# A change to a kernel

A Trainium2 kernel in Tile for eight cores. Each change is traced through the code before it is run; then its result is given, and at the end why.

## The kernel

This version passes the check below.

~~~python
import math
import numpy as np
import concourse.bass as bass
from concourse import mybir
from concourse.libnrt import PhysicalAddress, get_dma_mask_from_physical, logical_to_physical_core_id
F32, F16, BF, U32 = mybir.dt.float32, mybir.dt.float16, mybir.dt.bfloat16, mybir.dt.uint32
A = mybir.AluOpType
AF = mybir.ActivationFunctionType
X = mybir.AxisListType.X
EIGHT = ("core_a", "core_b", "hbm")
def input_shard_spec():
    return {
        "L0_attn_x": (("core_a", "core_b"), None, None),
        "L0_attn_W_dt": (None, "hbm"),
        "L0_attn_b_dt": ("hbm",),
        "L0_attn_A_log": ("hbm", None),
        "L0_attn_D": ("hbm",),
        "L0_ffn_wq": (None, EIGHT),
        "L0_ffn_bq": (EIGHT,),
        "L0_ffn_wk": (None, EIGHT),
        "L0_ffn_bk": (EIGHT,),
        "L0_ffn_wv": (None, EIGHT),
        "L0_ffn_bv": (EIGHT,),
    }
C_I, C_Z, C_IOTA, C_IOTB, C_TCOL, C_BAT = 0, 128, 376, 440, 504, 508
C_END = 516
CH = [(0, 128), (128, 256), (384, 128)]
def _const16():
    p = np.arange(128)
    c = np.zeros((128, C_END), np.float32)
    c[:, C_I:C_I + 128] = np.eye(128)
    c[p, C_Z + 120 + p // 16] = 1.0
    c[:, C_IOTA:C_IOTA + 64] = np.arange(64)[None, :]
    c[:, C_IOTB:C_IOTB + 64] = 511 - 2 * np.arange(64)[None, :]
    c[:, C_TCOL:C_TCOL + 4] = p[:, None] + 128 * np.arange(4)[None, :]
    c[:, C_BAT:C_BAT + 8] = 512 * (np.arange(8) // 2)[None, :]
    return c.astype(np.float16)
def _trig():
    inv = 1.0 / 10000.0 ** (np.arange(0, 128, 2, dtype=np.float32) / np.float32(128))
    ang = np.arange(512, dtype=np.float32)[:, None] * inv.astype(np.float32)
    return np.concatenate([np.cos(ang), np.cos(ang), np.sin(ang), np.sin(ang)], -1).astype(np.float16)
def kernel(tc, ins, outs):
    nc = tc.nc
    ve, sc, pe, gp, sp = nc.vector, nc.scalar, nc.tensor, nc.gpsimd, nc.sync
    out = outs[0][:, :, :].flatten_outer_dims()
    W = {k: ins[k][tuple(slice(None) for _ in ins[k].shape)] for k in ins}
    cst_d = nc.inline_tensor(_const16(), name="cst16")
    eye_d = nc.inline_tensor(np.eye(128, dtype=np.float32), name="eye32")
    trig_d = nc.inline_tensor(_trig(), name="trig16")
    ENG = mybir.EngineType
    with (
        tc.sbuf_pool(name="w", bufs=1) as wp,
        tc.sbuf_pool(name="t", bufs=2) as tp,
        tc.psum_pool(name="ps", bufs=1) as pp,
    ):
        def psum(tag, bufs):
            return pp.tile([128, 512], F32, tag=tag, bufs=bufs, name=f"ps_{tag}")
        def psA():
            return psum("A", 2)
        def psB():
            return psum("B", 4)
        def psO():
            return psum("O", 1)
        def T(shape, dt, name):
            return wp.tile(list(shape), dt, name=name)
        yall = [T([128, 8, n_], F16, f"yall{c}") for c, (_, n_) in enumerate(CH[:2])]
        yp = T([128, 128], F16, "yp")
        ball = [T([128, 8, 128 if n_ == 128 else 256], BF, f"ball{c}") for c, (_, n_) in enumerate(CH)]
        xg = T([128, 8, 130], F16, "xg")
        aall = T([128, 8, 64], BF, "aall")
        fall = T([128, 2, 256], BF, "fall")
        xn = T([128, 4, 256], BF, "xn")
        cw = T([128, 2, 1024], BF, "cw")
        cst = T([128, C_END], F16, "cst")
        win = T([128, 2, 512], BF, "win")
        wx = T([128, 2, 160], BF, "wx")
        wdt = T([128, 128], BF, "wdt")
        wout = T([128, 2, 256], BF, "wout")
        rowsL = T([32, 128], BF, "rowsL")
        alog = T([128, 16], BF, "alog")
        cbr = T([1, 256], BF, "cbr")
        bdr = T([1, 128], BF, "bdr")
        bvr = T([1, 128], BF, "bvr")
        dbc = T([128, 128], BF, "dbc")
        I32 = T([128, 128], F32, "I32")
        wrb = T([128, 256], BF, "wrb")
        zz = T([128, 256], F16, "zz")
        ve.memset(zz[:], 0.0)
        onesr = T([1, 256], F16, "onesr")
        ve.memset(onesr[:], 1.0)
        ve.memset(rowsL[:], 0.0)
        cwv = W["L0_attn_conv_w"].rearrange("(h o) i k -> h o (i k)", h=2)
        xv = W["L0_attn_x"][0].rearrange("(i p) c -> p i c", p=128)
        winv = W["L0_attn_W_in"].rearrange("(h p) c -> p h c", p=128)
        sp.dma_start(out=cst[:, 0:C_I + 128], in_=cst_d[:, 0:C_I + 128])
        sc.dma_start(out=cw[:, 0, :], in_=cwv[0])
        sp.dma_start(out=xn[:, 0, :], in_=xv[:, 0, :])
        sp.dma_start(out=win[:, :, 0:256], in_=winv[:, :, 0:256])
        sc.dma_start(out=cw[:, 1, :], in_=cwv[1])
        sc.preload_act_table_set("natural_log_exp_and_others")
        gp.dma_start(out=alog[:], in_=W["L0_attn_A_log"][:, :])
        gp.dma_start(out=cbr[:], in_=W["L0_attn_conv_b"][None, :])
        gp.dma_start(out=bdr[:], in_=W["L0_attn_b_dt"][None, :])
        sp.dma_start(out=wx[:], in_=W["L0_attn_W_x"].rearrange("(h p) c -> p h c", p=128))
        sp.dma_start(out=xn[:, 1:3, :], in_=xv[:, 1:3, :])
        sp.dma_start(out=wdt[:], in_=W["L0_attn_W_dt"][:, :])
        sp.dma_start(out=cst[:, C_I + 128:], in_=cst_d[:, C_I + 128:])
        sp.dma_start(out=dbc[:], in_=W["L0_attn_D"][None, :].to_broadcast([128, 128]))
        sp.dma_start(out=xn[:, 3, :], in_=xv[:, 3, :])
        sp.dma_start(out=win[:, :, 256:512], in_=winv[:, :, 256:512])
        sp.dma_start(out=wout[:], in_=W["L0_attn_W_out"].rearrange("(h p) c -> p h c", p=128))
        sp.dma_start(out=I32[:], in_=eye_d[:])
        sp.dma_start(out=wrb[:], in_=W["L0_ffn_w_router"][None, :].to_broadcast([128, 256]))
        row_src = [("L0_ffn_bq", 2), ("L0_ffn_bk", 1), ("L0_ffn_ln1_w", 2), ("L0_ffn_ln2_w", 2), ("L0_ffn_w_router", 2)]
        r0 = {}
        n = 0
        for name, k in row_src:
            r0[name] = n
            sp.dma_start(out=rowsL[n:n + k, :], in_=W[name].rearrange("(k c) -> k c", c=128))
            n += k
        sp.dma_start(out=bvr[:], in_=W["L0_ffn_bv"][None, :])
        G = T([128, 4, 512], F16, "G")
        sp.dma_start(out=G[:, :, 256:512], in_=trig_d.rearrange("(i p) c -> p i c", p=128))
        wqk = T([128, 2, 3, 128], BF, "wqk")
        wv_ = T([128, 2, 128], BF, "wv_")
        wo = T([128, 16, 256], BF, "wo")
        wg = T([128, 2, 1024], BF, "wg")
        wu = T([128, 2, 1024], BF, "wu")
        wd = T([128, 8, 256], BF, "wd")
        sp.dma_start(out=wqk[:, :, 0:2, :], in_=W["L0_ffn_wq"].rearrange("(h p) (a c) -> p h a c", p=128, a=2))
        sp.dma_start(out=wqk[:, :, 2, :], in_=W["L0_ffn_wk"].rearrange("(h p) c -> p h c", p=128))
        sp.dma_start(out=wv_[:], in_=W["L0_ffn_wv"].rearrange("(h p) c -> p h c", p=128))
        sp.dma_start(out=wo[:], in_=W["L0_ffn_wo"].rearrange("(j p) c -> p j c", p=128))
        sp.dma_start(out=wg[:], in_=W["L0_ffn_w_gate"].rearrange("(h p) c -> p h c", p=128))
        sp.dma_start(out=wu[:], in_=W["L0_ffn_w_up"].rearrange("(h p) c -> p h c", p=128))
        sp.dma_start(out=wd[:], in_=W["L0_ffn_w_down"].rearrange("(j p) c -> p j c", p=128))
        I16 = cst[:, C_I:C_I + 128]
        pid_v = ve.partition_id()
        half_v = ve.snap(pid_v % 2)
        pid_p = pe.partition_id()
        half_p = pe.snap(pid_p % 2)
        oth_p = pe.snap(1 - pid_p % 2)
        bat_p = pe.snap((pid_p // 2) * 2)
        half_g = gp.snap(gp.partition_id() % 2)
        def const(v, name):
            t = T([128, 1], F32, name)
            gp.memset(t[:], v)
            return t
        eps5 = const(1e-5, "eps5")
        eps6 = const(1e-6, "eps6")
        epsr = const(1e-11, "epsr")
        epsb = const(2.5e-11, "epsb")
        ones16 = T([128, 128], F16, "ones16")
        gp.memset(ones16[:], 1.0)
        gp.memset(yp[:], 0.0)
        gp.memset(fall[:], 0.0)
        cT = T([128, 2, 4, 256], F16, "cT")
        cwr = cw[:].rearrange("p h (i k) -> p h i k", k=4)
        E16 = T([128, 2048], F16, "E16")
        EA = T([128, 2, 2048], BF, "EA")
        a32 = T([128, 16], F32, "a32")
        ah = T([128, 2, 16], BF, "ah")
        wxB = T([128, 2, 2, 128], F16, "wxB")
        diagD = T([128, 128], F16, "diagD")
        xT = T([128, 2, 512], BF, "xT")
        xcp = T([128, 2, 516], F16, "xcp")
        gp.memset(xcp[:, :, 0:3], 0.0)
        u = T([128, 2, 512], F16, "u")
        BC = T([128, 2, 512], F16, "BC")
        delta = T([128, 512], F16, "delta")
        du = T([128, 512], F16, "du")
        sr = T([128, 512], F16, "sr")
        dAr = {k: [T([128, k, 512 // k + 2], F32, f"dA{k}_{j}") for j in range(3)] for k in (2, 4)}
        bur = {k: [T([128, k, 512 // k + 2], F16, f"bu{k}_{j}") for j in range(3)] for k in (2, 4)}
        HH = [T([128, 16, n_ + 2], F16, f"HH{c}") for c, (_, n_) in enumerate(CH)]
        st = T([128, 4, 6], F32, "st")
        mv = T([128, 4, 2], F32, "mv")
        ow = T([128, 4], F32, "ow")
        lv = T([128, 3, 4], F32, "lv")
        dl = T([128, 2, 4], F32, "dl")
        rstd = T([128, 4], F32, "rstd")
        rc = T([128, 2, 4], F32, "rc")
        nb = T([128, 4], F32, "nb")
        score = T([128, 4], F32, "score")
        wrf = T([128, 256], F32, "wrf")
        sw = T([128, 1], F32, "sw")
        X1 = T([128, 4, 256], F16, "X1")
        vecs = T([128, 32], F32, "vecs")
        vrot = T([128, 32], F32, "vrot")
        wrot = T([128, 2, 3, 128], BF, "wrot")
        rrot = T([32, 128], BF, "rrot")
        wrc = T([128, 2], F16, "wrc")
        iot = T([128, 2, 32], F16, "iot")
        iot4 = T([128, 4, 32], F16, "iot4")
        cnt = T([128, 4, 2], F32, "cnt")
        scale = 1.0 / math.sqrt(128.0)
        scr = T([128, 4], F16, "scr")
        def vec(name, k=0):
            j = r0[name] + k
            return vecs[:, j:j + 1]
        def v2(ap, n):
            return ap[:, 0:2 * n].rearrange("p (h t) -> p h t", h=2)
        def evict(eng, dst, src):
            if eng is sc:
                sc.activation(dst, src, AF.Copy)
            else:
                ve.tensor_copy(dst, src)
        def warm(k, n):
            ps = psB()
            for _ in range(k):
                pe.matmul(ps[:, 0:n], zz[:, 0:128], zz[:, 0:n], start=True, stop=True)
        def conv_weights(oh):
            for ih in range(2):
                ps = psB()
                for k in range(4):
                    pe.matmul(ps[:, k * 128:(k + 1) * 128], cwr[:, oh, ih * 128:(ih + 1) * 128, k], I16, start=True, stop=True)
                evict(sc if ih == 0 else ve, cT[:, ih, :, oh * 128:(oh + 1) * 128], ps[:].rearrange("p (k o) -> p k o", k=4))
        def f1(c, eng):
            t0, n = CH[c]
            ps = psA()
            for h in range(2):
                for i in range(n // 128):
                    pe.matmul(ps[:, h * n + i * 128:h * n + (i + 1) * 128], xn[:, t0 // 128 + i, h * 128:(h + 1) * 128], I16, start=True, stop=True)
            evict(eng, xT[:, :, t0:t0 + n], v2(ps, n))
        def f2(c):
            t0, n = CH[c]
            ps = psA()
            for o in range(2):
                for h in range(2):
                    pe.matmul(ps[:, o * n:(o + 1) * n], win[:, h, o * 128:(o + 1) * 128], xT[:, h, t0:t0 + n], start=(h == 0), stop=(h == 1))
            return lambda eng: evict(eng, xcp[:, :, 3 + t0:3 + t0 + n], v2(ps, n))
        def conv_mms(c, ps):
            t0, n = CH[c]
            for o in range(2):
                first = True
                for h in range(2):
                    for k in range(4):
                        pe.matmul(ps[:, o * n:(o + 1) * n], cT[:, h, k, o * 128:(o + 1) * 128], xcp[:, h, t0 + k:t0 + k + n], start=first, stop=False)
                        first = False
                        yield
                pe.matmul(ps[:, o * n:(o + 1) * n], cbr[:, o * 128:(o + 1) * 128], onesr[:, 0:n], start=False, stop=True)
                yield
        def run(gen, k=99):
            for _ in range(k):
                if next(gen, 1):
                    return
        def silu_a(ps, w, tag):
            e = tp.tile([128, w], F32, tag=tag, name=tag)
            sc.activation(e[:], ps[:, 0:w], AF.Exp, scale=-1.0)
            sc.activation(e[:], e[:], AF.Ln, bias=1.0)
            sc.activation(e[:], e[:], AF.Exp, scale=-1.0)
            return e
        def f3u(c, ps, e):
            t0, n = CH[c]
            ve.tensor_tensor(u[:, :, t0:t0 + n], v2(ps, n), v2(e, n), A.mult)
        def f4(c, eng):
            t0, n = CH[c]
            sl = slice(t0, t0 + n)
            ps, pb = psA(), psA()
            for h in range(2):
                pe.matmul(ps[:, 0:n], wx[:, h, 0:128], u[:, h, sl], start=(h == 0), stop=(h == 1))
            dt = tp.tile([128, 256], F16, tag="dt", name="dt")
            evict(eng, dt[:, 0:n], ps[:, 0:n])
            for z in range(2):
                for h in range(2):
                    pe.matmul(pb[:, z * n:(z + 1) * n], wxB[:, h, z, :], u[:, h, sl], start=(h == 0), stop=(h == 1))
            def wdt_mm():
                pe.matmul(ps[:, 256:256 + n], wdt[:], dt[:, 0:n], start=True, stop=False)
                pe.matmul(ps[:, 256:256 + n], bdr[:], onesr[:, 0:n], start=False, stop=True)
            p = tp.tile([128, 256], F32, tag="p", name="p")
            def softplus():
                sc.activation(p[:, 0:n], ps[:, 256:256 + n], AF.Exp)
                sc.activation(p[:, 0:n], p[:, 0:n], AF.Ln, bias=1.0)
            def bc():
                sc.activation(BC[:, :, sl], v2(pb, n), AF.Copy)
            def fin():
                ve.scalar_tensor_tensor(delta[:, sl], p[:, 0:n], 20.0, ps[:, 256:256 + n], A.min, A.max)
                ve.tensor_tensor(du[:, sl], delta[:, sl], u[:, bass.ds(half_v, 1), sl].rearrange("p a t -> p (a t)"), A.mult)
            return wdt_mm, softplus, bc, fin
        def gate(t0, n):
            sl = slice(t0, t0 + n)
            ps = psA()
            for h in range(2):
                pe.matmul(ps[:, 0:n], win[:, h, bass.ds(half_p * 128 + 256, 128)], xT[:, h, sl], start=(h == 0), stop=(h == 1))
            e = silu_a(ps, n, f"eg{n}")
            return lambda: ve.tensor_tensor(sr[:, sl], ps[:, 0:n], e[:], A.mult)
        ybank = psum("Y", 1)
        units = []
        for c, (_, n_) in enumerate(CH):
            units += [(c, g, 512 // n_) for g in range(0, 16, 512 // n_)]
        first = {c: min(i for i, w in enumerate(units) if w[0] == c) for c in range(3)}
        pdu = {}
        dub_ = {}
        hcs = {}
        def ring(i):
            c, g0, k = units[i]
            return dAr[k][i % 3], bur[k][i % 3]
        def bcast(i):
            c, g0, k = units[i]
            t0, n = CH[c]
            sl = slice(t0, t0 + n)
            pd, pu = psB(), psB()
            pdu[i] = (pd, pu)
            for j in range(k):
                g = g0 + j
                pe.matmul(pu[:, j * n:(j + 1) * n], E16[:, g * 128:(g + 1) * 128], du[:, sl], start=True, stop=True)
            for j in range(k):
                g = g0 + j
                for z in range(2):
                    pe.matmul(pd[:, j * n:(j + 1) * n], EA[:, z, g * 128:(g + 1) * 128], delta[:, sl], start=(z == 0), stop=(z == 1))
        def act(i):
            c, g0, k = units[i]
            pd, pu = pdu[i]
            dA, bu_ = ring(i)
            dub = tp.tile([128, 512], F16, tag="dub", bufs=3, name="dub")
            dub_[i] = dub
            sc.activation(dub[:], pu[:], AF.Copy)
            sc.activation(dA[:, :, 2:], pd[:].rearrange("p (j t) -> p j t", j=k), AF.Exp)
        def bu(i, eng=None):
            c, g0, k = units[i]
            t0, n = CH[c]
            (eng or ve).tensor_tensor(ring(i)[1][:, :, 2:], dub_[i][:].rearrange("p (j t) -> p j t", j=k),
                                      BC[:, 0:1, t0:t0 + n].to_broadcast([128, k, n]), A.mult)
        def carry(i):
            c, g0, k = units[i]
            if c:
                gp.tensor_copy(ring(i)[1][:, :, 1], HH[c - 1][:, g0:g0 + k, CH[c - 1][1] + 1])
        def scan(i):
            c, g0, k = units[i]
            f = lambda ap: ap.rearrange("p j t -> p (j t)")
            dA, bu_ = ring(i)
            ve.tensor_tensor_scan(f(HH[c][:, g0:g0 + k, :]), f(dA[:]), f(bu_[:]), 0.0, A.mult, A.add)
        def hc(i, eng=None):
            c, g0, k = units[i]
            t0, n = CH[c]
            h = tp.tile([128, 512], F16, tag="hc", bufs=5, name="hc")
            hcs[i] = h
            (eng or gp).tensor_tensor(h[:].rearrange("p (j t) -> p j t", j=k), HH[c][:, g0:g0 + k, 2:],
                                      BC[:, 1:2, t0:t0 + n].to_broadcast([128, k, n]), A.mult)
        def nsum(i):
            c, g0, k = units[i]
            t0, n = CH[c]
            y = ybank[:, t0:t0 + n]
            if g0 == 0:
                pe.matmul(y, diagD[:], u[:, bass.ds(half_p, 1), t0:t0 + n].rearrange("p a t -> p (a t)"), start=True, stop=False)
            for j in range(k):
                g = g0 + j
                pe.matmul(y, cst[:, C_Z + 120 - 8 * g:C_Z + 248 - 8 * g], hcs[i][:, j * n:(j + 1) * n], start=False, stop=(g == 15))
        def step(i, hc_eng=None, lag=3):
            if i + 1 < len(units) and units[i + 1][0] == units[i][0]:
                bcast(i + 1)
                act(i + 1)
                bu(i + 1)
                carry(i + 1)
            if i - lag >= 0:
                nsum(i - lag)
            scan(i)
            hc(i, hc_eng)
        def begin(c):
            i = first[c]
            bcast(i)
            act(i)
            bu(i)
            carry(i)
        def late_prep():
            gp.tensor_scalar(wrf[:], wrb[:], 1.0, 0.0, A.mult, A.add)
            ve.reduce_sum(sw[:], wrb[:], axis=X)
            gp.tensor_scalar(sw[:], sw[:], 1.0 / 256, None, A.mult)
            gp.tensor_scalar(wrf[:], wrf[:], sw[:], 1.0, A.subtract, A.mult)
            gp.tensor_scalar(rrot[:, 0:64], rowsL[:, 64:128], -1.0, 1.0, A.mult, A.mult)
            gp.tensor_copy(rrot[:, 64:128], rowsL[:, 0:64])
            ps = psA()
            pe.matmul(ps[:, 0:32], rowsL[:], I16[0:32, 0:32], start=True, stop=True)
            pe.matmul(ps[:, 32:64], rrot[:], I16[0:32, 0:32], start=True, stop=True)
            sc.activation(vecs[:], ps[:, 0:32], AF.Copy)
            sc.activation(vrot[:], ps[:, 32:64], AF.Copy)
            j = r0["L0_ffn_bq"]
            gp.tensor_scalar(vecs[:, j:j + 2], vecs[:, j:j + 2], scale, None, A.mult)
            gp.tensor_scalar(vrot[:, j:j + 2], vrot[:, j:j + 2], scale, None, A.mult)
            gp.tensor_copy(wrc[:], vecs[:, r0["L0_ffn_w_router"]:r0["L0_ffn_w_router"] + 2])
            for z in range(2):
                gp.tensor_copy(iot[:, z, :], cst[:, bass.ds(half_g * 32 + (C_IOTB if z else C_IOTA), 32)])
            for t in range(4):
                gp.tensor_copy(iot4[:, t, :], iot[:, 0 if t in (0, 3) else 1, :])
        def late_prep2():
            gp.tensor_scalar(wrot[:, :, :, 0:64], wqk[:, :, :, 64:128], -1.0, 1.0, A.mult, A.mult)
            gp.tensor_copy(wrot[:, :, :, 64:128], wqk[:, :, :, 0:64])
        shared = [yall[0][:], yall[1][:], yp[:], ball[0][:], ball[1][:], ball[2][:], xg[:], aall[:], fall[:]]
        with tc.collective(replica_groups=[list(range(8))], sems=9, shared_outs=shared) as cc, \
                tc.manual_schedule(engines={ENG.PE, ENG.DVE, ENG.Activation, ENG.Pool}):
            S = cc.sems
            def p2p(body):
                for arm in tc.SwitchCoreId([ENG.Pool], n=256):
                    r = arm.logical % 8
                    par = arm.node_id_4 & 1
                    def send(dst, src, to, sem):
                        pd = logical_to_physical_core_id(arm.logical - r + to, par, trn_type="TRN2")
                        pa = PhysicalAddress.from_phys(pd)
                        cc.remote_dma(dst, src, remote_sem=sem, pid=pa.pnc, routing_id=pa.rid,
                                      dma_engine_mask=get_dma_mask_from_physical(arm.pa.phys, pd))
                    def inc(frm):
                        ps_ = logical_to_physical_core_id(arm.logical - r + frm, par, trn_type="TRN2")
                        return bin(get_dma_mask_from_physical(ps_, arm.pa.phys)).count("1")
                    body(r, send, inc)
            def make_yg(c):
                t0, n = CH[c]
                yg = T([128, n], F16, f"yg{c}")
                ve.tensor_tensor(yg[:], ybank[:, t0:t0 + n], sr[:, t0:t0 + n], A.mult)
                return yg
            def send_y(c):
                yg = make_yg(c)
                i = cc.remote_dma_broadcast_einops(yall[c][:], yg[:], remote_sem=S[c], repeat="R p f -> S p R f")
                cc.wait_inc(S[c], i, acquire=[yall[c][:]])
            pso = {}
            def post_pre(c):
                t0, n = CH[c]
                nt = n // 128
                tt = t0 // 128
                ps = psO() if c < 2 else psA()
                pso[c] = ps
                pe.matmul(ps[:, 0:nt * 256], I16, xn[:, tt:tt + nt, :].rearrange("p i f -> p (i f)"), start=True, stop=False)
                for i in range(nt):
                    o = ps[:, i * 256:(i + 1) * 256]
                    pe.matmul(o, onesr[:, 0:128], cbr[:], start=False, stop=False)
                    for h in range(2):
                        for k in range(4):
                            b = t0 + i * 128 + k
                            pe.matmul(o, xcp[:, h, b:b + 128], cT[:, h, k, :], start=False, stop=False)
            def post_y(c):
                t0, n = CH[c]
                nt = n // 128
                for i in range(nt):
                    o = pso[c][:, i * 256:(i + 1) * 256]
                    for h in range(2):
                        pe.matmul(o, yall[c][:, bass.ds(bat_p + h, 1), i * 128:(i + 1) * 128].rearrange("p a t -> p (a t)"),
                                  wout[:, h, :], start=False, stop=(h == 1 and i == nt - 1))
            def tiles(c):
                t0, n = CH[c]
                return [(t0 // 128 + i, pso[c][:, i * 256:(i + 1) * 256]) for i in range(n // 128)]
            def cols(c):
                t0, n = CH[c]
                return slice(t0 // 128, (t0 + n) // 128)
            def post_stats(c):
                cs = cols(c)
                junk = tp.tile([128, 256], F32, tag="junk", name="junk")
                for t, o in tiles(c):
                    ve.bn_stats(st[:, t, :], o)
                for t, o in tiles(c):
                    ve.bn_aggr(mv[:, t, :], st[:, t, :])
                sc.activation(lv[:, 0, cs], mv[:, cs, 1], AF.Ln, bias=eps5[:])
                sc.activation(rstd[:, cs], lv[:, 0, cs], AF.Exp, scale=-0.5)
                for t, o in tiles(c):
                    ve.tensor_tensor_reduce(out=junk[:], in0=o, in1=wrf[:], op0=A.mult, op1=A.add,
                                            accum_out=ow[:, t:t + 1], scale=1.0, scalar=0.0)
                ve.tensor_tensor(score[:, cs], ow[:, cs], rstd[:, cs], A.mult)
                ve.scalar_tensor_tensor(nb[:, cs], mv[:, cs, 0], -1.0, rstd[:, cs], A.mult, A.mult)
            def post_rows(c):
                cs = cols(c)
                sc.activation(lv[:, 1, cs], mv[:, cs, 1], AF.Ln, scale=1.0 + 1e-6, bias=epsr[:])
                sc.activation(lv[:, 2, cs], mv[:, cs, 1], AF.Ln, scale=1.0 + 2.5e-6, bias=epsb[:])
                for t, o in tiles(c):
                    sc.activation(X1[:, t, :], o, AF.Identity, scale=rstd[:, t:t + 1], bias=nb[:, t:t + 1])
                gp.tensor_tensor(dl[:, :, cs], lv[:, 1:3, cs], lv[:, 0:1, cs].to_broadcast([128, 2, cs.stop - cs.start]), A.subtract)
                sc.activation(rc[:, :, cs], dl[:, :, cs], AF.Exp, scale=-0.5)
                for t, o in tiles(c):
                    gp.tensor_scalar(G[:, t, 0:256], X1[:, t, :], rc[:, 0, t:t + 1], 1.0, A.mult, A.mult)
            def post_base(c):
                base = tp.tile([128, 2, 256], BF, tag="base", name="base")
                for i, (t, o) in enumerate(tiles(c)):
                    gp.tensor_scalar(base[:, i, :], X1[:, t, :], rc[:, 1, t:t + 1], 1.0, A.mult, A.mult)
                if CH[c][1] == 128:
                    mineb = tp.tile([128, 128], BF, tag="minebh", name="minebh")
                    gp.tensor_copy(mineb[:], base[:, 0, bass.ds(half_g * 128, 128)])
                else:
                    mineb = tp.tile([128, 256], BF, tag="mineb", name="mineb")
                    gp.tensor_copy(mineb[:], base[:, bass.ds(half_g, 1), :].rearrange("p a f -> p (a f)"))
                t0, n = CH[c]
                i = cc.remote_dma_broadcast_einops(ball[c][:], mineb[:], remote_sem=S[2 + c], repeat="R p f -> S p R f")
                cc.wait_inc(S[2 + c], i, acquire=[ball[c][:]])
                ov = out.rearrange("(b t) f -> t b f", b=4)
                if n == 128:
                    sp.dma_start(out=ov[t0:t0 + 128], in_=ball[c][:].rearrange("p (b h) f -> p b (h f)", b=4))
                else:
                    for h in range(2):
                        sp.dma_start(out=ov[t0 + h * 128:t0 + (h + 1) * 128], in_=ball[c][:].rearrange("p (b h) f -> p h b f", b=4)[:, h])
            warm(13, 256)
            psw = psB()
            pe.matmul(psw[:, 0:1], zz[:, 0:128], zz[:, bass.ds(half_p, 1)], start=True, stop=True)
            ve.tensor_copy(scr[:, 0:1], zz[:, bass.ds(half_v, 1)])
            gp.tensor_copy(scr[:, 1:2], zz[:, bass.ds(half_g, 1)])
            for k in (2, 4):
                for j in range(3):
                    gp.memset(dAr[k][j][:, :, 0:2], 0.0)
                    gp.memset(bur[k][j][:, :, 0:2], 0.0)
            sc.activation(a32[:], alog[:], AF.Exp)
            f1(0, ve)
            ve.tensor_scalar(a32[:], a32[:], 1e30, -1.0, A.min, A.mult)
            ve.tensor_copy(ah[:, 0, :], a32[:])
            ve.tensor_tensor(ah[:, 1, :], a32[:], ah[:, 0, :], A.subtract)
            def selectors(eng, k, what):
                i3 = I16[:, k * 32:(k + 1) * 32, None].to_broadcast([128, 32, 16])
                for w in what:
                    if w == 2:
                        eng.tensor_copy(E16[:, k * 512:(k + 1) * 512].rearrange("p (a b) -> p a b", b=16), i3)
                    else:
                        eng.tensor_tensor(EA[:, w, k * 512:(k + 1) * 512].rearrange("p (a b) -> p a b", b=16), i3,
                                          ah[:, w:w + 1, :].to_broadcast([128, 32, 16]), A.mult)
            warm(4, 128)
            f2(0)(ve)
            selectors(gp, 0, (2,))
            selectors(gp, 1, (2, 0))
            conv_weights(0)
            conv_weights(1)
            selectors(ve, 0, (0, 1))
            for h in range(2):
                gp.tensor_copy(wxB[:, h].rearrange("p z (a b) -> p z a b", b=16),
                               wx[:, h, 128:160].rearrange("p (z b) -> p z b", z=2)[:, :, None, :].to_broadcast([128, 2, 8, 16]))
            selectors(gp, 1, (1,))
            gp.tensor_tensor(diagD[:], I16, dbc[:], A.mult)
            selectors(gp, 2, (2, 0, 1))
            f1(1, ve)
            ps0 = psA()
            run(conv_mms(0, ps0))
            e0 = silu_a(ps0, 256, "e256")
            x1c = f2(1)
            f3u(0, ps0, e0)
            x1c(ve)
            wdt0, sp0, bc0, fin0 = f4(0, ve)
            ps1 = psO()
            cv1 = conv_mms(1, ps1)
            run(cv1, 3)
            wdt0()
            run(cv1, 8)
            sp0()
            bc0()
            fin0()
            begin(0)
            run(cv1)
            selectors(gp, 3, (2, 0, 1))
            step(0)
            e1 = silu_a(ps1, 512, "e512")
            step(1)
            f3u(1, ps1, e1)
            wdt1, sp1, bc1, fin1 = f4(1, sc)
            wdt1()
            step(2)
            sp1()
            bc1()
            fin1()
            begin(1)
            step(3)
            f1(2, sc)
            step(4)
            f2(2)(sc)
            g0 = gate(0, 384)
            step(5)
            g0()
            late_prep()
            ps2 = psA()
            run(conv_mms(2, ps2))
            step(6)
            send_y(0)
            e2 = silu_a(ps2, 256, "e256")
            post_pre(0)
            step(7)
            f3u(2, ps2, e2)
            wdt2, sp2, bc2, fin2 = f4(2, sc)
            wdt2()
            step(8)
            sp2()
            bc2()
            fin2()
            post_y(0)
            post_stats(0)
            late_prep2()
            step(9)
            g1 = gate(384, 128)
            post_rows(0)
            step(10)
            g1()
            post_base(0)
            post_pre(1)
            begin(2)
            step(11, ve)
            bcast(13)
            act(13)
            bu(13)
            carry(13)
            nsum(9)
            nsum(10)
            nsum(11)
            scan(12)
            hc(12)
            send_y(1)
            bcast(14)
            act(14)
            bu(14)
            carry(14)
            scan(13)
            hc(13)
            bcast(15)
            act(15)
            bu(15)
            carry(15)
            nsum(12)
            scan(14)
            hc(14)
            post_pre(2)
            post_y(1)
            nsum(13)
            scan(15)
            hc(15, ve)
            nsum(14)
            nsum(15)
            yg2 = make_yg(2)
            def swap(r, send, inc):
                send(yp[:], yg2[:], r ^ 1, S[5])
                cc.wait_inc(S[5], inc(r ^ 1), acquire=[yp[:]])
            p2p(swap)
            pe.matmul(pso[2][:, 0:256], yg2[:], wout[:, bass.ds(half_p, 1), :].rearrange("p a f -> p (a f)"), start=False, stop=False)
            post_stats(1)
            post_rows(1)
            psSa, psSb = psB(), psB()
            jk = T([128, 512], BF, "jk")
            jk2 = T([128, 512], BF, "jk2")
            P = T([128, 4, 32], F16, "P")
            rk = T([128, 4], F32, "rk")
            gp.memset(cnt[:], 0.0)
            def spread(bank, t):
                pe.matmul(bank[:, t * 128:(t + 1) * 128], score[:, t:t + 1].to_broadcast([128, 128]), I32[:], start=True, stop=True)
            def count(t, a, b, z):
                if t in (0, 3):
                    ve.tensor_scalar(jk[:, a:b], psSa[:, a:b], score[:, t:t + 1], 0.0, A.is_gt, A.add, accum_out=cnt[:, t, z:z + 1])
                else:
                    sc.activation(jk2[:, a:b], psSb[:, a:b], AF.Sign, scale=-1.0, bias=score[:, t:t + 1], accum_out=cnt[:, t, z:z + 1])
            pe.matmul(pso[2][:, 0:256], yp[:], wout[:, bass.ds(oth_p, 1), :].rearrange("p a f -> p (a f)"), start=False, stop=True)
            for bank in (psSa, psSb):
                for t in range(3):
                    spread(bank, t)
            post_stats(2)
            count(0, 0, 384, 0)
            count(1, 0, 384, 0)
            count(2, 0, 384, 0)
            spread(psSa, 3)
            spread(psSb, 3)
            post_rows(2)
            count(1, 384, 512, 1)
            count(2, 384, 512, 1)
            count(3, 0, 512, 0)
            count(0, 384, 512, 1)
            ve.tensor_tensor(rk[:], cnt[:, :, 0], cnt[:, :, 1], A.add)
            ve.tensor_tensor(P[:], iot4[:], rk[:, :, None].to_broadcast([128, 4, 32]), A.is_equal)
            psG, psT, psX = psB(), psB(), psA()
            for k in range(4):
                for t in range(4):
                    dst = psG[:, k * 32:(k + 1) * 32] if k < 2 else psT[:, (k - 2) * 32:(k - 1) * 32]
                    pe.matmul(dst, G[:, t, k * 128:(k + 1) * 128], P[:, t, :], start=(t == 0), stop=(t == 3))
            for t in range(4):
                pe.matmul(psT[0:32, 64:65], P[:, t, :], cst[:, C_TCOL + t:C_TCOL + t + 1], start=(t == 0), stop=(t == 3))
            pay = T([128, 130], F16, "pay")
            gp.memset(pay[:, 128:130], 0.0)
            for h in range(2):
                ve.tensor_scalar(pay[:, 32 * h:32 * h + 32], psG[:, 32 * h:32 * h + 32], vec("L0_ffn_ln1_w", h), None, A.mult)
            sc.activation(pay[:, 64:128], psT[:, 0:64], AF.Copy)
            sc.activation(pay[0:32, 128:129], psT[0:32, 64:65], AF.Copy)
            i = cc.remote_dma_broadcast_einops(xg[:], pay[:], remote_sem=S[6], repeat="R p f -> S p R f")
            cc.wait_inc(S[6], i, acquire=[xg[:]])
            post_base(1)
            post_base(2)
            for h in range(2):
                for t in range(4):
                    pe.matmul(psX[:, h * 32:(h + 1) * 32], X1[:, t, h * 128:(h + 1) * 128], P[:, t, :], start=(t == 0), stop=(t == 3))
            xo = T([128, 2, 32], F16, "xo")
            ve.tensor_copy(xo[:].rearrange("p h t -> p (h t)"), psX[:, 0:64])
            psg = psA()
            for h in range(2):
                pe.matmul(psg[0:32, 256:257], xo[:, h, :], wrc[:, h:h + 1], start=(h == 0), stop=(h == 1))
            for h in range(2):
                pe.matmul(psg[0:32, h * 128:(h + 1) * 128], xo[:, h, :], I16, start=True, stop=True)
            gc = T([32, 2], F32, "gc")
            sc.activation(gc[:, 0:1], psg[0:32, 256:257], AF.Exp, scale=-1.0)
            sc.activation(gc[:, 0:1], gc[:, 0:1], AF.Ln, bias=1.0)
            sc.activation(gc[:, 0:1], gc[:, 0:1], AF.Exp, scale=-1.0)
            ve.tensor_scalar(gc[:, 1:2], gc[:, 0:1], -1.0, 2.0, A.mult, A.add)
            v0 = T([32, 256], F32, "v0")
            ve.tensor_scalar(v0[:], psg[0:32, 0:256], gc[:, 1:2], None, A.mult)
            gcol = T([128, 2], F32, "gcol")
            gc16 = T([128, 2], F16, "gc16")
            idx = T([128, 2], U32, "idx")
            for q in range(4):
                gp.tensor_tensor(gcol[32 * q:32 * q + 32, :], xg[0:32, bass.ds(q, 2, step=4), 128], cst[0:32, bass.ds(C_BAT + q, 2, step=4)], A.add)
            gp.tensor_copy(gc16[:], gcol[:])
            gp.tensor_copy(idx[:], gcol[:])
            hT = [xg[:, :, 32 * h:32 * h + 32] for h in range(2)]
            cos = xg[:, :, 64:96]
            sin = xg[:, :, 96:128]
            cs2 = xg[:, :, 64:128].rearrange("p r (z s) -> p z r s", z=2)
            v3 = lambda ap: ap.rearrange("p (r s) -> p r s", r=8)
            v32 = lambda ap: ap.rearrange("p z (r s) -> p z r s", r=8)
            rope = T([128, 3, 256], F16, "rope")
            t1 = T([128, 3, 2, 256], F16, "t1")
            qb = T([128, 2, 2, 256], F16, "qb")
            hcc = T([128, 2, 256], F16, "hcc")
            mask = T([128, 2, 128], F16, "mask")
            proj = {}
            for a in (2, 0, 1):
                ps = psB()
                proj[a] = ps
                for z, w in ((0, wqk), (1, wrot)):
                    for h in range(2):
                        pe.matmul(v3(ps[:, z * 256:(z + 1) * 256]), w[:, h, a, :], hT[h], start=(h == 0), stop=(h == 1))
                j = r0["L0_ffn_bq"] + a
                if a < 2:
                    for z, b in ((0, vecs), (1, vrot)):
                        sc.activation(qb[:, a, z, :], ps[:, z * 256:(z + 1) * 256], AF.Identity, scale=scale, bias=b[:, j:j + 1])
            jk_ = r0["L0_ffn_bk"]
            ve.scalar_tensor_tensor(v3(t1[:, 2, 0, :]), v3(proj[2][:, 0:256]), vecs[:, jk_:jk_ + 1], cos, A.add, A.mult)
            ve.scalar_tensor_tensor(v3(t1[:, 2, 1, :]), v3(proj[2][:, 256:512]), vrot[:, jk_:jk_ + 1], sin, A.add, A.mult)
            ve.tensor_tensor(rope[:, 2, :], t1[:, 2, 0, :], t1[:, 2, 1, :], A.add)
            ve.tensor_copy(hcc[:].rearrange("p h (r s) -> p h r s", r=8), xg[:, :, 0:64].rearrange("p r (h s) -> p h r s", h=2))
            psm = psA()
            for j in range(2):
                pe.matmul(psm[:, j * 128:(j + 1) * 128], gc16[:, j:j + 1].to_broadcast([128, 128]), I16, start=True, stop=True)
            for a in range(2):
                ve.tensor_tensor(v32(t1[:, a]), v32(qb[:, a]), cs2, A.mult)
                ve.tensor_tensor(rope[:, a, :], t1[:, a, 0, :], t1[:, a, 1, :], A.add)
                if a == 0:
                    for j in range(2):
                        ve.tensor_scalar(mask[:, j, :], psm[:, j * 128:(j + 1) * 128], gcol[:, j:j + 1], -60000.0, A.is_gt, A.mult)
            psv = psB()
            vt = T([128, 2, 128], BF, "vt")
            for i in range(2):
                for h in range(2):
                    pe.matmul(psv[:, i * 128:(i + 1) * 128], hcc[:, h, i * 128:(i + 1) * 128], wv_[:, h, :], start=(h == 0), stop=False)
                pe.matmul(psv[:, i * 128:(i + 1) * 128], onesr[:, 0:128], bvr[:], start=False, stop=True)
            sc.activation(vt[:].rearrange("p i f -> p (i f)"), psv[:, 0:256], AF.Copy)
            nmx = T([128, 4], BF, "nmx")
            pT = T([128, 2, 384], BF, "pT")
            attn = T([128, 8, 2, 32], BF, "attn")
            rs = T([128, 2, 256], F32, "rs")
            q_ = lambda a, i: rope[:, a, i * 128:(i + 1) * 128]
            k_ = lambda i: rope[:, 2, i * 128:(i + 1) * 128]
            S1, S2 = {}, {}
            for a in range(2):
                ps = psB()
                S1[a] = ps
                pe.matmul(ps[:, 0:128], q_(a, 0), k_(0), start=True, stop=False)
                pe.matmul(ps[:, 0:128], I16, mask[:, 0, :], start=False, stop=True)
                pe.matmul(ps[:, 128:384], q_(a, 1), rope[:, 2, :], start=True, stop=False)
                pe.matmul(ps[:, 256:384], I16, mask[:, 1, :], start=False, stop=True)
                for i, (o, n_) in enumerate(((0, 128), (128, 256))):
                    ve.reduce_max(nmx[:, 2 * a + i:2 * a + i + 1], ps[:, o:o + n_], axis=X, negate=True)
            for a in range(2):
                ps = psB()
                S2[a] = ps
                nm = lambda i: nmx[:, 2 * a + i:2 * a + i + 1].to_broadcast([128, 128])
                for o, kk, qq in ((0, 0, 0), (128, 0, 1), (256, 1, 1)):
                    pe.matmul(ps[:, o:o + 128], k_(kk), q_(a, qq), start=True, stop=False)
                    if kk == qq:
                        pe.matmul(ps[:, o:o + 128], mask[:, kk, :], I16, start=False, stop=False)
                    pe.matmul(ps[:, o:o + 128], nm(qq), I16, start=False, stop=True)
                sc.activation(pT[:, a, :], ps[:, 0:384], AF.Exp)
            pv, pss = {}, {}
            for a in range(2):
                pss[a] = psA()
                for lhs0, lhs1, ps in ((ones16[:], ones16[:], pss[a]), (vt[:, 0, :], vt[:, 1, :], None)):
                    if ps is None:
                        ps = pv[a] = psB()
                    pe.matmul(ps[:, 0:256], lhs0, pT[:, a, 0:256], start=True, stop=False)
                    pe.matmul(ps[:, 128:256], lhs1, pT[:, a, 256:384], start=False, stop=True)
                sc.activation(rs[:, a, :], pss[a][:, 0:256], AF.Ln)
                sc.activation(rs[:, a, :], rs[:, a, :], AF.Exp, scale=-1.0)
                ve.tensor_tensor(attn[:, :, a, :], pv[a][:, 0:256].rearrange("p (s t) -> p s t", s=8),
                                 rs[:, a, :].rearrange("p (s t) -> p s t", s=8), A.mult)
            i = cc.remote_dma_broadcast_einops(aall[:], attn[:].rearrange("p s a t -> p s (a t)"), remote_sem=S[7], rearrange="R p S f -> S p R f")
            cc.wait_inc(S[7], i, acquire=[aall[:]])
            av = aall[:].rearrange("p r (a t) -> p (r a) t", a=2)
            psx = psB()
            for h in range(2):
                pe.matmul(psx[:, h * 32:(h + 1) * 32], I16, xo[:, h, :], start=True, stop=False)
                for j in range(16):
                    pe.matmul(psx[:, h * 32:(h + 1) * 32], wo[:, j, h * 128:(h + 1) * 128], av[:, j, :], start=False, stop=(j == 15))
            x1 = T([128, 64], F16, "x1")
            ve.tensor_copy(x1[:], psx[:, 0:64])
            sq2 = T([128, 64], F16, "sq2")
            ve.tensor_tensor(sq2[:], x1[:], x1[:], A.mult)
            ps = psA()
            for h in range(2):
                pe.matmul(ps[:, 0:32], ones16[:], sq2[:, h * 32:(h + 1) * 32], start=(h == 0), stop=(h == 1))
            r2 = T([128, 32], F32, "r2")
            sc.activation(r2[:], ps[:, 0:32], AF.Ln, scale=1.0 / 256, bias=eps6[:])
            sc.activation(r2[:], r2[:], AF.Exp, scale=-0.5)
            h2 = T([128, 2, 32], BF, "h2")
            for h in range(2):
                ve.scalar_tensor_tensor(h2[:, h, :], x1[:, h * 32:(h + 1) * 32], vec("L0_ffn_ln2_w", h), r2[:], A.mult, A.mult)
            pg, pu = psB(), psB()
            for w, ps in ((wg, pg), (wu, pu)):
                for j in range(8):
                    for h in range(2):
                        pe.matmul(ps[:, j * 32:(j + 1) * 32], w[:, h, j * 128:(j + 1) * 128], h2[:, h, :], start=(h == 0), stop=(h == 1))
            psF = psO()
            Fv = psF[0:32, 0:256]
            for h in range(2):
                pe.matmul(psF[0:32, h * 128:(h + 1) * 128], x1[:, h * 32:(h + 1) * 32], I16, start=(h == 0), stop=False)
            eg = T([128, 256], F32, "eg")
            sc.activation(eg[:], pg[:, 0:256], AF.Exp, scale=-1.0)
            sc.activation(eg[:], eg[:], AF.Ln, bias=1.0)
            sc.activation(eg[:], eg[:], AF.Exp, scale=-1.0)
            gs = T([128, 256], F32, "gs")
            ve.tensor_copy(gs[:], pg[:, 0:256])
            ag = T([128, 256], F32, "ag")
            ve.tensor_tensor(ag[:], pu[:, 0:256], gs[:], A.mult)
            actm = T([128, 8, 32], BF, "actm")
            ve.tensor_tensor(actm[:].rearrange("p j t -> p (j t)"), ag[:], eg[:], A.mult)
            for j in range(8):
                pe.matmul(Fv, actm[:, j, :], wd[:, j, :], start=False, stop=(j == 7))
            vv = T([32, 256], F32, "vv")
            ve.scalar_tensor_tensor(vv[:], Fv, gc[:, 0:1], v0[:], A.mult, A.add)
            fs = T([32, 6], F32, "fs")
            fm = T([32, 2], F32, "fm")
            ve.bn_stats(fs[:], vv[:])
            ve.bn_aggr(fm[:], fs[:])
            fr = T([32, 1], F32, "fr")
            sc.activation(fr[:], fm[:, 1:2], AF.Ln, bias=eps5[0:32, :])
            sc.activation(fr[:], fr[:], AF.Exp, scale=-0.5)
            fin = T([32, 256], BF, "fin")
            ve.tensor_scalar(fin[:], vv[:], fm[:, 0:1], fr[:], A.subtract, A.mult)
            def collect(r, send, inc):
                q = 32 * (r % 4)
                send(fall[q:q + 32, r // 4, :], fin[:], 0, S[8])
                if r == 0:
                    cc.wait_inc(S[8], sum(inc(k) for k in range(8)), acquire=[fall[:]])
            p2p(collect)
        scat = []
        for j in range(2):
            scat.append(gp.indirect_dma_start(out[:, :], bass.IndirectOffsetOnAxis(ap=idx[:, j:j + 1], axis=0), fall[:, j, :], None))
~~~

## The check

Each version is built for the chip and then run in the instruction-level simulator with its race detector on. The run must end, and the outputs must be finite and agree with the reference within bounds. A version can fail by a data race, a semaphore race, a deadlock, NaN or inf, wrong values, a read of memory that it has not written, or a refusal by the build. The simulator fills memory that was never written with NaN and refuses most reads of bytes that still belong to an earlier tile. Tile gives a tile its slot at its first write; tiles of one tag take their slots in the order in which the code first writes them, while other ready work may be reordered; a deadlock over slots is found when the kernel is built.

## Change 1, to the kernel above

~~~diff
--- before.py
+++ after.py
@@ -93,10 +93,10 @@
         xv = W["L0_attn_x"][0].rearrange("(i p) c -> p i c", p=128)
         winv = W["L0_attn_W_in"].rearrange("(h p) c -> p h c", p=128)
         sp.dma_start(out=cst[:, 0:C_I + 128], in_=cst_d[:, 0:C_I + 128])
+        sc.dma_start(out=xn[:, 0, :], in_=xv[:, 0, :])
         sc.dma_start(out=cw[:, 0, :], in_=cwv[0])
-        sp.dma_start(out=xn[:, 0, :], in_=xv[:, 0, :])
         sp.dma_start(out=win[:, :, 0:256], in_=winv[:, :, 0:256])
-        sc.dma_start(out=cw[:, 1, :], in_=cwv[1])
+        sp.dma_start(out=cw[:, 1, :], in_=cwv[1])
         sc.preload_act_table_set("natural_log_exp_and_others")
         gp.dma_start(out=alog[:], in_=W["L0_attn_A_log"][:, :])
         gp.dma_start(out=cbr[:], in_=W["L0_attn_conv_b"][None, :])
@@ -303,11 +303,11 @@
             pdu[i] = (pd, pu)
             for j in range(k):
                 g = g0 + j
-                pe.matmul(pu[:, j * n:(j + 1) * n], E16[:, g * 128:(g + 1) * 128], du[:, sl], start=True, stop=True)
+                for z in range(2):
+                    pe.matmul(pd[:, j * n:(j + 1) * n], EA[:, z, g * 128:(g + 1) * 128], delta[:, sl], start=(z == 0), stop=(z == 1))
             for j in range(k):
                 g = g0 + j
-                for z in range(2):
-                    pe.matmul(pd[:, j * n:(j + 1) * n], EA[:, z, g * 128:(g + 1) * 128], delta[:, sl], start=(z == 0), stop=(z == 1))
+                pe.matmul(pu[:, j * n:(j + 1) * n], E16[:, g * 128:(g + 1) * 128], du[:, sl], start=True, stop=True)
         def act(i):
             c, g0, k = units[i]
             pd, pu = pdu[i]
@@ -386,8 +386,7 @@
             gp.tensor_scalar(wrot[:, :, :, 0:64], wqk[:, :, :, 64:128], -1.0, 1.0, A.mult, A.mult)
             gp.tensor_copy(wrot[:, :, :, 64:128], wqk[:, :, :, 0:64])
         shared = [yall[0][:], yall[1][:], yp[:], ball[0][:], ball[1][:], ball[2][:], xg[:], aall[:], fall[:]]
-        with tc.collective(replica_groups=[list(range(8))], sems=9, shared_outs=shared) as cc, \
-                tc.manual_schedule(engines={ENG.PE, ENG.DVE, ENG.Activation, ENG.Pool}):
+        with tc.collective(replica_groups=[list(range(8))], sems=9, shared_outs=shared) as cc:
             S = cc.sems
             def p2p(body):
                 for arm in tc.SwitchCoreId([ENG.Pool], n=256):
@@ -483,20 +482,6 @@
                 else:
                     for h in range(2):
                         sp.dma_start(out=ov[t0 + h * 128:t0 + (h + 1) * 128], in_=ball[c][:].rearrange("p (b h) f -> p h b f", b=4)[:, h])
-            warm(13, 256)
-            psw = psB()
-            pe.matmul(psw[:, 0:1], zz[:, 0:128], zz[:, bass.ds(half_p, 1)], start=True, stop=True)
-            ve.tensor_copy(scr[:, 0:1], zz[:, bass.ds(half_v, 1)])
-            gp.tensor_copy(scr[:, 1:2], zz[:, bass.ds(half_g, 1)])
-            for k in (2, 4):
-                for j in range(3):
-                    gp.memset(dAr[k][j][:, :, 0:2], 0.0)
-                    gp.memset(bur[k][j][:, :, 0:2], 0.0)
-            sc.activation(a32[:], alog[:], AF.Exp)
-            f1(0, ve)
-            ve.tensor_scalar(a32[:], a32[:], 1e30, -1.0, A.min, A.mult)
-            ve.tensor_copy(ah[:, 0, :], a32[:])
-            ve.tensor_tensor(ah[:, 1, :], a32[:], ah[:, 0, :], A.subtract)
             def selectors(eng, k, what):
                 i3 = I16[:, k * 32:(k + 1) * 32, None].to_broadcast([128, 32, 16])
                 for w in what:
@@ -505,40 +490,58 @@
                     else:
                         eng.tensor_tensor(EA[:, w, k * 512:(k + 1) * 512].rearrange("p (a b) -> p a b", b=16), i3,
                                           ah[:, w:w + 1, :].to_broadcast([128, 32, 16]), A.mult)
-            warm(4, 128)
-            f2(0)(ve)
+            gp.tensor_copy(scr[:, 1:2], zz[:, bass.ds(half_g, 1)])
+            for k in (4, 2):
+                for j in range(3):
+                    gp.memset(dAr[k][j][:, :, 0:2], 0.0)
+                    gp.memset(bur[k][j][:, :, 0:2], 0.0)
             selectors(gp, 0, (2,))
             selectors(gp, 1, (2, 0))
-            conv_weights(0)
-            conv_weights(1)
-            selectors(ve, 0, (0, 1))
             for h in range(2):
                 gp.tensor_copy(wxB[:, h].rearrange("p z (a b) -> p z a b", b=16),
                                wx[:, h, 128:160].rearrange("p (z b) -> p z b", z=2)[:, :, None, :].to_broadcast([128, 2, 8, 16]))
             selectors(gp, 1, (1,))
             gp.tensor_tensor(diagD[:], I16, dbc[:], A.mult)
             selectors(gp, 2, (2, 0, 1))
-            f1(1, ve)
-            ps0 = psA()
-            run(conv_mms(0, ps0))
-            e0 = silu_a(ps0, 256, "e256")
-            x1c = f2(1)
-            f3u(0, ps0, e0)
-            x1c(ve)
-            wdt0, sp0, bc0, fin0 = f4(0, ve)
-            ps1 = psO()
-            cv1 = conv_mms(1, ps1)
-            run(cv1, 3)
-            wdt0()
-            run(cv1, 8)
-            sp0()
-            bc0()
-            fin0()
-            begin(0)
-            run(cv1)
             selectors(gp, 3, (2, 0, 1))
+            with tc.manual_schedule(engines={ENG.PE, ENG.DVE, ENG.Activation}):
+                warm(10, 256)
+                psw = psB()
+                pe.matmul(psw[:, 0:1], zz[:, 0:128], zz[:, bass.ds(half_p, 1)], start=True, stop=True)
+                warm(3, 256)
+                ve.tensor_copy(scr[:, 0:1], zz[:, bass.ds(half_v, 1)])
+                sc.activation(a32[:], alog[:], AF.Exp)
+                f1(0, ve)
+                conv_weights(0)
+                x0c = f2(0)
+                x0c(ve)
+                conv_weights(1)
+                ve.tensor_scalar(a32[:], a32[:], 1e30, -1.0, A.min, A.mult)
+                ve.tensor_copy(ah[:, 0, :], a32[:])
+                ve.tensor_tensor(ah[:, 1, :], a32[:], ah[:, 0, :], A.subtract)
+                ps0 = psA()
+                cv0 = conv_mms(0, ps0)
+                run(cv0, 9)
+                f1(1, ve)
+                run(cv0)
+                selectors(ve, 0, (0, 1))
+                e0 = silu_a(ps0, 256, "e256")
+                x1c = f2(1)
+                f3u(0, ps0, e0)
+                x1c(ve)
+                wdt0, sp0, bc0, fin0 = f4(0, ve)
+                ps1 = psO()
+                cv1 = conv_mms(1, ps1)
+                run(cv1, 3)
+                wdt0()
+                run(cv1, 7)
+                sp0()
+                bc0()
+                fin0()
+                begin(0)
+                run(cv1)
+                e1 = silu_a(ps1, 512, "e512")
             step(0)
-            e1 = silu_a(ps1, 512, "e512")
             step(1)
             f3u(1, ps1, e1)
             wdt1, sp1, bc1, fin1 = f4(1, sc)
~~~

### Trace

1. The hunks, in order.
 - Hunk 1: the load of `xn[:, 0, :]` moves from `sp` to `sc`, ahead of `cw[:, 0, :]`, and the load of `cw[:, 1, :]` moves from `sc` to `sp`.
 - Hunk 2: in `bcast`, the `EA`/`delta` matmuls into `pd` now come before the `E16`/`du` matmuls into `pu` (tag B, 4 bufs).
 - Hunk 3: the `manual_schedule` around the whole body, Pool included, is dropped.
 - Hunk 4: the opening block is removed: warm-up, `psw`, scratch copies, edge memsets of `dAr`/`bur`, the `a32` and `ah` computations, and `f1(0, ve)`.
 - Hunk 5: the Pool work is gathered before a new `manual_schedule` for PE, DVE and Activation. Inside that block the removed opening lines of PE, DVE and Activation return, `conv_mms(0, ...)` is split around `f1(1, ve)`, and `e1 = silu_a(ps1, 512, "e512")` comes before `step(0)`. `step(0)` and all that follows have no manual schedule.

2. Hunk 1. All three loads still precede their readers in the code: `f1(0, ve)` reads `xn[:, 0:2]` and `conv_weights` reads `cwr`. The destinations are disjoint. DMA issue from SP or ACT lands on the same 16 engines and neither queue orders completion, but Tile makes each reader wait on the load's semaphore. `sc` and `sp` are both legal issuers for a plain copy without a cast, if dtypes agree as they did on the other queue. Nothing fails here.

3. Hunk 2. For unit 0, c=0, n=256, k=2: `pd[:, 0:256]` gets z=0 with start and z=1 with stop, then `pd[:, 256:512]` likewise. `pu` follows in a different bank. Each group in `pd` closes before the next opens, so clearing the bank's written-bits with the second `start` does not harm the finished first half: the data stay, and nothing accumulates there again. The first-write order of the two B tiles becomes `pd`, `pu`, matching the `psB(), psB()` order. Closed.

4. Hunk 5, PSUM slots on tag A (2 bufs). First writes in order: `f1(0)` in slot 0, `f2(0)` in slot 1, `ps0` (after `f1(0)`'s evict) in slot 0, `f1(1)` (after `x0c(ve)`) in slot 1, `f2(1)` (after the evict of `f1(1)`) in slot 1. Then `f4(0)` needs two slots. `f3u(0, ps0, e0)` frees one and `x1c(ve)` frees the other, both earlier in the code. Program order is feasible there.

5. The split of `conv_mms(0, ps0)`. Each `o` yields 2·4+1 = 9 times, so `run(cv0, 9)` completes `o=0` with its `cbr` bias. The generator then stops between groups, and `f1(1)` writes another bank. `run(cv0)` performs `o=1`. For `cv1`, `run(cv1, 3)`, `run(cv1, 7)` and `run(cv1)` make 3+7+8 = 18 matmuls, the full count. `cv1` sits in the O bank and `wdt0()` writes `ps` in A, so no open group is disturbed. `e1` reads `ps1` after the final `run(cv1)`. Closed.

6. Does dropping the outer manual schedule open a slot deadlock later? Tags are first written in code order. Take the earliest unissued instruction: everything before it has run, so every earlier tile whose accesses all lie before it is releasable, and no later tile of that tag can have taken its slot. A feasible program order therefore stays feasible. `pso[2]` holds one A slot for long; that code is unchanged. No deadlock shows.

7. Hunk 5, the Pool work. The new code order is:
 `gp.tensor_copy(scr[:, 1:2], ...)`, the `dAr`/`bur` memsets, `selectors(gp, 0, (2,))`, `selectors(gp, 1, (2, 0))`, `wxB`, `selectors(gp, 1, (1,))`, `diagD`, `selectors(gp, 2, (2, 0, 1))`, `selectors(gp, 3, (2, 0, 1))`, and only then `with tc.manual_schedule(...)`.
 Who writes each operand before that point?
 - `I16`: the `cst` DMA, issued near the top.
 - `wx` and `dbc`: DMAs, also near the top.
 - `zz`: `ve.memset(zz[:], 0.0)`.
 - `E16`, `wxB` and `diagD`: destinations only.
 Those operands are covered.

8. What of `ah`? `selectors` with w=0 or 1 runs
 `eng.tensor_tensor(EA[:, w, k * 512:(k + 1) * 512]..., i3, ah[:, w:w + 1, :].to_broadcast([128, 32, 16]), A.mult)`.
 The first such call is `selectors(gp, 1, (2, 0))`, which reads `ah[:, 0, :]`. The writers of `ah` are
 `ve.tensor_copy(ah[:, 0, :], a32[:])` and `ve.tensor_tensor(ah[:, 1, :], a32[:], ah[:, 0, :], A.subtract)`.
 Hunk 4 removed both from their place ahead of `selectors`, and hunk 5 puts them inside the manual block, after `conv_weights(1)`. No other line writes `ah`: its declaration `ah = T([128, 2, 16], BF, "ah")` has no memset and no DMA.

9. Could Tile's reordering save the read? Tile derives dependencies from the order of the code. The read is traced before the write, so the pair is a write-after-read: the DVE write must wait for the Pool read, not the reverse. The freedom to reorder ready work cannot place the write first without breaking that edge. On every schedule, the Pool reads of `ah` come before any write.

10. Extent. `selectors(gp, 1, (2, 0))`, `(1,)`, `selectors(gp, 2, ...)` and `selectors(gp, 3, ...)` build `EA` columns 512 to 2047, which are g=4 to 15, for both z. Only k=0, by `selectors(ve, 0, (0, 1))`, comes after the writes and is right. Had the run continued, NaN would enter `EA`, then `pd` of unit 2 (g=4), then `dA` and the scan.

11. How does it show first? `ah` also receives its slot only at its first write, so at the Pool read the tile has had no write at all. The read of a tile never written is the first event, ahead of any NaN in an output. Whether it is caught while building or in simulation is not settled by the printed lines; either way it is a read of unwritten memory.

12. Remaining places. The edge memsets still precede `act` and `scan` in the code. `half_g`, `half_p` and `half_v` are snapped earlier. `e512` is one tile with tag bufs of 2, and its earlier place adds no conflict, since `f3u(1, ps1, e1)` still follows.

13. Weighing. The queue swap, the matmul swap, the slot order and the split generators all close. The moved Pool `selectors` meet `ah` before its only writers on every schedule. The forecast is a failure by a read of never-written memory. NaN is the next likeliest label, and a deadlock over the unslotted tile comes behind it.

Verdict before the run: it reads memory that it has not written, or goes out of bounds (chance of passing: 3 in 100).

### Result

The version read memory that it had not written, or went out of bounds.

~~~text
concourse.bass_interp.WorkerFailure: Worker process crashed during simulation: 1 (exit code 1), 2 (exit code 1), 3 (exit code 1), 4 (exit code 1), 5 (exit code 1), 6 (exit code 1), 7 (exit code 1), 8 (exit code 1)
Worker 1 raised RuntimeError: Attempt to read data for sbuf tensor ah_194 (id: 48) accessed memory that's uninitialized
(The other workers' errors are in this exception's `raised`, and on stderr.)
~~~

## Trying a fix

Step 8 found this: the uninitialized `ah_194` of Worker 1's message is the `ah` that `selectors(gp, 1, (2, 0))` reads before its writers. The repair has to trace the `a32`/`ah` chain ahead of that call, which keeps the Pool work gathered before the manual block.

~~~diff
--- before.py
+++ after.py
@@ -497,4 +497,8 @@
                     gp.memset(bur[k][j][:, :, 0:2], 0.0)
             selectors(gp, 0, (2,))
+            sc.activation(a32[:], alog[:], AF.Exp)
+            ve.tensor_scalar(a32[:], a32[:], 1e30, -1.0, A.min, A.mult)
+            ve.tensor_copy(ah[:, 0, :], a32[:])
+            ve.tensor_tensor(ah[:, 1, :], a32[:], ah[:, 0, :], A.subtract)
             selectors(gp, 1, (2, 0))
             for h in range(2):
@@ -511,5 +515,4 @@
                 warm(3, 256)
                 ve.tensor_copy(scr[:, 0:1], zz[:, bass.ds(half_v, 1)])
-                sc.activation(a32[:], alog[:], AF.Exp)
                 f1(0, ve)
                 conv_weights(0)
@@ -517,7 +520,4 @@
                 x0c(ve)
                 conv_weights(1)
-                ve.tensor_scalar(a32[:], a32[:], 1e30, -1.0, A.min, A.mult)
-                ve.tensor_copy(ah[:, 0, :], a32[:])
-                ve.tensor_tensor(ah[:, 1, :], a32[:], ah[:, 0, :], A.subtract)
                 ps0 = psA()
                 cv0 = conv_mms(0, ps0)
~~~

Both halves of `ah` are now written in the code before any `selectors` call reads them, so each Pool read waits for its DVE write. The four lines touch no PSUM tile and need only the `alog` load. The remaining risk is a second fault that the first hid. A pass is the likelier outcome. Chance of passing: 77 in 100.

The patched version passed the check.

The pass confirms that the patched version reads `ah` only after its writes and that no second fault shows under the check; it was not run on a chip. The patch cures the fault by read-after-write dependencies. It gives up the change's place for the `a32`/`ah` lines inside the manual block, while the Pool work stays gathered ahead of it. The other hunks passed only together; none was tested alone.

## Why change 1 failed

The rule: a value must be written earlier in the code than its reader, because Tile takes dependencies from the traced order and no scheduling turns a write-after-read round. It follows from how Tile tracks accesses; the runs agree with it. Before the change, both writes of `ah` stood ahead of the first `selectors` call. A chip would be harmed: `EA` columns 512 to 2047 would be built from leftover bytes, giving wrong decay factors (not run).

The trace in hindsight. Steps 8 and 9 decided it, and they hold. Steps 2, 3 and 10 misread the first chunk, `(0, 128)`. `f1(0, ve)` reads only `xn[:, 0, :]`, not `xn[:, 0:2]`. Unit 0 has n=128 and k=4, so `pd` takes four groups of 128 columns, not two of 256. g=4 belongs to unit 1, not unit 2. The conclusions of these steps stand: the loads still precede their readers, each group in `pd` still closes before the next opens, and the columns built from `ah` too early are still 512 to 2047. Other recounts hold: 2·4+1 = 9 matmuls per `o`, 3+7+8 = 18 for `cv1`, and g=4 to 15 for columns 512 to 2047.

Step 11 left open whether the build or the simulation would catch it; the simulation's workers reported it. Step 6 rested on a general argument about slots; the patched version, which keeps the smaller manual block, was built and passed, so no slot deadlock was found in it. Step 2 assumed matching dtypes, since the inputs' dtypes are not printed; the patched version keeps those loads and passes.

To carry over. When a change hoists instructions ahead of code that still holds writes, on the same engine or another, list each operand that the hoisted instructions read and find its writer earlier in the code; Tile orders a read traced before a write as a write-after-read.
